# First block: the expert-weight loads into the staging buffer `raw` move from the SP queue to the GpSimd queue

A Trainium2 kernel in raw Bass, reviewed for correctness before it was run.

## The reference

~~~python
import numpy as np
import jax
import jax.numpy as jnp
def _softmax(x, axis=-1):
    return jax.nn.softmax(x, axis=axis)
def _gelu(x):
    return jax.nn.gelu(x, approximate=True)
def _silu(x):
    return jax.nn.silu(x)
def _sigmoid(x):
    return jax.nn.sigmoid(x)
def _layernorm(x, axis=-1, eps=1e-05):
    m = jnp.mean(x, axis=axis, keepdims=True)
    v = jnp.var(x, axis=axis, keepdims=True)
    return (x - m) / jnp.sqrt(v + eps)
def _scatter_add(tgt, idx, src, axis=0):
    return tgt.at[idx].add(src)
def _segment_sum(src, seg, n):
    return jax.ops.segment_sum(src, seg, n)
kernel_name = 'mk_prb_d1_jaxref_r8_7519e2'
def setup_inputs(seed: int=0):
    np.random.seed(seed)
    _w = jnp.asarray
    def _L0_attn_setup():
        import jax, jax.numpy as jnp
        import numpy as np
        import math
        D_MODEL = 128
        N_HEADS = 16
        D_K = D_MODEL // N_HEADS
        BATCH = 4
        SEQ = 256
        TRAINING_PROGRESS = 0.25
        CONVERGENCE_PHASE = 0.5
        TENSION = abs(1.0 - 1.0)
        def _pos_encoding(seq_len, d, yellow):
            phase_mod = 0.1 * math.sin(2.0 * math.pi * TRAINING_PROGRESS)
            i_even = jnp.arange(0, d, 2, dtype=jnp.float32)
            denom = jnp.power(10000.0, 2.0 * i_even / d) * (1.0 + yellow * phase_mod)
            pos = jnp.arange(seq_len, dtype=jnp.float32)
            ang = pos[:, None] / denom[None, :]
            pe = jnp.zeros((seq_len, d), jnp.float32)
            pe = pe.at[:, 0::2].set(jnp.sin(ang))
            pe = pe.at[:, 1::2].set(jnp.cos(ang))
            return pe
        key = jax.random.key(seed)
        ks = jax.random.split(key, 8)
        x = jax.random.normal(ks[0], (BATCH, SEQ, D_MODEL), dtype=jnp.float32)
        rby = jax.random.uniform(ks[1], (3,), dtype=jnp.float32)
        s = 0.02
        Wq = jax.random.normal(ks[2], (D_MODEL, D_MODEL), dtype=jnp.float32) * s
        Wk = jax.random.normal(ks[3], (D_MODEL, D_MODEL), dtype=jnp.float32) * s
        Wv = jax.random.normal(ks[4], (D_MODEL, D_MODEL), dtype=jnp.float32) * s
        Wo = jax.random.normal(ks[5], (D_MODEL, D_MODEL), dtype=jnp.float32) * s
        bq = jnp.zeros((D_MODEL,), jnp.float32)
        bk = jnp.zeros((D_MODEL,), jnp.float32)
        bv = jnp.zeros((D_MODEL,), jnp.float32)
        bo = jnp.zeros((D_MODEL,), jnp.float32)
        ln_gamma = jnp.ones((D_MODEL,), jnp.float32)
        ln_beta = jnp.zeros((D_MODEL,), jnp.float32)
        return {'x': x, 'rby': rby, 'Wq': Wq, 'bq': bq, 'Wk': Wk, 'bk': bk, 'Wv': Wv, 'bv': bv, 'Wo': Wo, 'bo': bo, 'ln_gamma': ln_gamma, 'ln_beta': ln_beta}
    _L0_attn_in = _L0_attn_setup()
    def _L0_ffn_setup():
        import jax, jax.numpy as jnp
        import numpy as np
        HIDDEN = 128
        FFN = 4 * HIDDEN
        NUM_EXPERTS = 8
        TOP_K = 2
        B, S = (4, 256)
        key = jax.random.key(seed)
        ks = jax.random.split(key, 7)
        scale = 0.02
        return {'x': jax.random.normal(ks[0], (B, S, HIDDEN), dtype=jnp.float32), 'gate_w': jax.random.normal(ks[1], (HIDDEN, NUM_EXPERTS), dtype=jnp.float32) * scale, 'gate_b': jnp.zeros((NUM_EXPERTS,), dtype=jnp.float32), 'w1': jax.random.normal(ks[2], (NUM_EXPERTS, HIDDEN, FFN), dtype=jnp.float32) * scale, 'b1': jnp.zeros((NUM_EXPERTS, FFN), dtype=jnp.float32), 'w2': jax.random.normal(ks[3], (NUM_EXPERTS, FFN, HIDDEN), dtype=jnp.float32) * scale, 'b2': jnp.zeros((NUM_EXPERTS, HIDDEN), dtype=jnp.float32)}
    _L0_ffn_in = _L0_ffn_setup()
    _d = {'L0_attn_x': _L0_attn_in['x'], 'L0_attn_rby': _L0_attn_in['rby'], 'L0_attn_Wq': _L0_attn_in['Wq'], 'L0_attn_bq': _L0_attn_in['bq'], 'L0_attn_Wk': _L0_attn_in['Wk'], 'L0_attn_bk': _L0_attn_in['bk'], 'L0_attn_Wv': _L0_attn_in['Wv'], 'L0_attn_bv': _L0_attn_in['bv'], 'L0_attn_Wo': _L0_attn_in['Wo'], 'L0_attn_bo': _L0_attn_in['bo'], 'L0_attn_ln_gamma': _L0_attn_in['ln_gamma'], 'L0_attn_ln_beta': _L0_attn_in['ln_beta'], 'L0_ffn_gate_w': _L0_ffn_in['gate_w'], 'L0_ffn_gate_b': _L0_ffn_in['gate_b'], 'L0_ffn_w1': _L0_ffn_in['w1'], 'L0_ffn_b1': _L0_ffn_in['b1'], 'L0_ffn_w2': _L0_ffn_in['w2'], 'L0_ffn_b2': _L0_ffn_in['b2']}
    _x0 = _d['L0_attn_x']
    _d['L0_attn_x'] = jax.random.normal(jax.random.fold_in(jax.random.key(seed), 1), (4, 1024, 128), dtype=_x0.dtype)
    del _x0
    return _d
def reference(L0_attn_x, L0_attn_rby, L0_attn_Wq, L0_attn_bq, L0_attn_Wk, L0_attn_bk, L0_attn_Wv, L0_attn_bv, L0_attn_Wo, L0_attn_bo, L0_attn_ln_gamma, L0_attn_ln_beta, L0_ffn_gate_w, L0_ffn_gate_b, L0_ffn_w1, L0_ffn_b1, L0_ffn_w2, L0_ffn_b2):
    def _L0_attn_ref(x, rby, Wq, bq, Wk, bk, Wv, bv, Wo, bo, ln_gamma, ln_beta):
        import jax, jax.numpy as jnp
        import numpy as np
        import math
        D_MODEL = 128
        N_HEADS = 16
        D_K = D_MODEL // N_HEADS
        BATCH = 4
        SEQ = 256
        TRAINING_PROGRESS = 0.25
        CONVERGENCE_PHASE = 0.5
        TENSION = abs(1.0 - 1.0)
        def _pos_encoding(seq_len, d, yellow):
            phase_mod = 0.1 * math.sin(2.0 * math.pi * TRAINING_PROGRESS)
            i_even = jnp.arange(0, d, 2, dtype=jnp.float32)
            denom = jnp.power(10000.0, 2.0 * i_even / d) * (1.0 + yellow * phase_mod)
            pos = jnp.arange(seq_len, dtype=jnp.float32)
            ang = pos[:, None] / denom[None, :]
            pe = jnp.zeros((seq_len, d), jnp.float32)
            pe = pe.at[:, 0::2].set(jnp.sin(ang))
            pe = pe.at[:, 1::2].set(jnp.cos(ang))
            return pe
        B, S, d = x.shape
        red, blue, yellow = (rby[0], rby[1], rby[2])
        x = x + _pos_encoding(S, d, yellow)[None, :, :]
        def proj(W, b):
            return (x @ W.T + b).reshape(B, S, N_HEADS, D_K).transpose(0, 2, 1, 3)
        Q, K, V = (proj(Wq, bq), proj(Wk, bk), proj(Wv, bv))
        scale = jnp.sqrt(D_K * (1.0 + TENSION * red))
        logits = jnp.einsum('bhqd,bhkd->bhqk', Q, K) / scale
        scale_matrix = 1.0 + red * 0.1 + blue * 0.05 + yellow * 0.15
        logits = logits * scale_matrix
        attn = jax.nn.softmax(logits, axis=-1)
        eps_adaptive = 0.1 * math.sin(2.0 * math.pi * CONVERGENCE_PHASE)
        out = jnp.einsum('bhqk,bhkd->bhqd', attn, V) * (1.0 + yellow * eps_adaptive)
        out = out.transpose(0, 2, 1, 3).reshape(B, S, d)
        out = out @ Wo.T + bo
        x = x + out
        mean = jnp.mean(x, axis=-1, keepdims=True)
        var = jnp.var(x, axis=-1, keepdims=True)
        eps_rby = 1e-05 * (1.0 + blue * 0.1)
        gamma_rby = ln_gamma * (1.0 + red * 0.1 + yellow * 0.05)
        normalized = (x - mean) / jnp.sqrt(var + eps_rby)
        return normalized * gamma_rby + ln_beta
    def _L0_ffn_ref(x, gate_w, gate_b, w1, b1, w2, b2):
        import jax, jax.numpy as jnp
        import numpy as np
        HIDDEN = 128
        FFN = 4 * HIDDEN
        NUM_EXPERTS = 8
        TOP_K = 2
        B, S = (4, 256)
        b, s, h = x.shape
        xt = x.reshape(b * s, h)
        probs = jax.nn.softmax(xt @ gate_w + gate_b, axis=-1)
        _, idx = jax.lax.top_k(probs, TOP_K)
        one_hot = jax.nn.one_hot(idx, NUM_EXPERTS, dtype=xt.dtype)
        mask = (one_hot.sum(axis=1) > 0).astype(xt.dtype)
        h1 = jax.nn.relu(jnp.einsum('th,ehf->etf', xt, w1) + b1[:, None, :])
        out_e = jnp.einsum('etf,efh->eth', h1, w2) + b2[:, None, :]
        out = jnp.einsum('eth,te->th', out_e, mask)
        return out.reshape(b, s, h)
    x = L0_attn_x
    xn = _layernorm(x, axis=-1)
    x = x + _L0_attn_ref(xn, L0_attn_rby, L0_attn_Wq, L0_attn_bq, L0_attn_Wk, L0_attn_bk, L0_attn_Wv, L0_attn_bv, L0_attn_Wo, L0_attn_bo, L0_attn_ln_gamma, L0_attn_ln_beta) + _L0_ffn_ref(xn, L0_ffn_gate_w, L0_ffn_gate_b, L0_ffn_w1, L0_ffn_b1, L0_ffn_w2, L0_ffn_b2)
    return x
_drawn_inputs = setup_inputs
def setup_inputs(seed=0):
    import zlib
    import numpy as np
    out = dict(_drawn_inputs(seed))
    spreads = {'L0_attn_bq': (0.0, 0.8),
     'L0_attn_bk': (0.0, 0.8),
     'L0_attn_bv': (0.0, 0.787),
     'L0_attn_bo': (0.0, 0.1),
     'L0_attn_ln_gamma': (1.0, 0.2),
     'L0_attn_ln_beta': (0.0, 0.1),
     'L0_ffn_gate_b': (0.0, 0.1),
     'L0_ffn_b1': (0.0, 0.371),
     'L0_ffn_b2': (0.0, 0.1)}
    factors = {'L0_attn_Wq': 8.0, 'L0_attn_Wk': 8.0, 'L0_attn_Wv': 4.215, 'L0_attn_Wo': 3.356}
    for name, (base, spread) in spreads.items():
        noise = np.random.default_rng([zlib.crc32(name.encode()), seed]).standard_normal(out[name].shape)
        drawn = base * np.exp(spread * noise) if base else spread * noise
        out[name] = jnp.asarray(drawn.astype(out[name].dtype))
    for name, factor in factors.items():
        out[name] = (out[name] * factor).astype(out[name].dtype)
    return out
~~~

## The kernel before

This version passed the check below.

Parts that the change does not touch are left out, as marked.

~~~python
from contextlib import ExitStack
import concourse.bass as bass
from concourse import mybir
F32 = mybir.dt.float32
BF16 = mybir.dt.bfloat16
F32R = mybir.dt.float32r
ALU = mybir.AluOpType
ACT = mybir.ActivationFunctionType
AX_X = mybir.AxisListType.X
P = 128
B, S, D = 4, 1024, 128
H, DK = 16, 8
NT = S // P
E, F = 8, 512
FT = F // P
CH = 512
NC = S // CH
U = 4
NG = H // U
NU = B * NG
NW = NU * NC
PARTS = 3
PROD = PARTS * PARTS * DK
KR = 96
KR2 = KR + PARTS
RING = 4
HALF = 2 * S
ITEMS = 16
LEAD = 3
PI = 3.14159265358979
PI_DOWN = 3.1415925
TILES = E * FT
CHUNKS = B * NC
LAG = 2
PARTS_STORES = PARTS * NG * 16
TAIL_STEPS = 16
TENSION = abs(1.0 - 1.0)
PHASE = 0.1
EPS_ADAPTIVE = 0.1 * 1.2246467991473532e-16
ROUND = 1.5 * 2.0 ** 23
TWO_PI_HI = 6.28125
TWO_PI_LO = 6.283185307179586 - 6.28125
# ... lines 43 to 62 left out
def build(nc, x, rby, wqT, bq, wkT, bk, wvT, bv, woT, bo, gamma, beta, gate_w, gate_b, w1, b1T, w2, b2T,
          ident_in, freq, pos, rank_in, out):
    with ExitStack() as whole:
        def sb(ctx, name, shape, dt=F32):
            return ctx.enter_context(nc.sbuf_tensor(name, shape, dt))
        def sem(name):
            return whole.enter_context(nc.semaphore(name))
        qk_parts = nc.dram_tensor("qk_parts", (2, NU, PARTS, DK, U, S), BF16, kind="Internal").ap()
        mask_rows = nc.dram_tensor("mask_rows", (B, E, S), BF16, kind="Internal").ap()
        xp_rows = nc.dram_tensor("xp_rows", (B, S, D), F32, kind="Internal").ap()
        attn_sums = nc.dram_tensor("attn_sums", (2, B, P, S), F32, kind="Internal").ap()
        bank = whole.enter_context(nc.psum_tensor("bank", [P, 8, CH], F32))
        X = sb(whole, "X", [P, B * NT, D])
        V = sb(whole, "V", [P, B * NT, D])
# ... lines 77 to 84 left out
        weights_in = sem("weights_in")
        experts_in = sem("experts_in")
        x_in = [sem(f"x_in{b}") for b in range(B)]
        setup_done = sem("setup_done")
# ... lines 89 to 129 left out
        high_ready = sem("high_ready")
        low_ready = sem("low_ready")
        hid_ready = sem("hid_ready")
        hid_relu = sem("hid_relu")
# ... lines 134 to 176 left out
        with ExitStack() as experts:
# ... lines 178 to 183 left out
            XTH = sb(experts, "XTH", [P, B * S], F32R)
            XTL = sb(experts, "XTL", [P, B * S], F32R)
            with ExitStack() as one:
# ... lines 187 to 192 left out
                posc = sb(one, "posc", [P, NT])
                ang = sb(one, "ang", [P, NT, D // 2])
                turns_ = sb(one, "turns_", [P, NT, D // 2])
                pe_ = sb(one, "pe_", [P, NT, D])
                bn = sb(one, "bn", [P, B * NT, 6])
                mean_var = sb(one, "mean_var", [P, B * NT, 2])
                stat = sb(one, "stat", [P, 3, B * NT])
                var, std, rstd = (stat[:, i, :] for i in range(3))
                xc = sb(one, "xc", [P, NT, D])
                xs = sb(one, "xs", [P, NT, D])
                xnT = sb(one, "xnT", [P, S])
                xpT = sb(one, "xpT", [P, S])
                q32 = sb(one, "q32", [P, S])
                k32 = sb(one, "k32", [P, S])
                parts = sb(one, "parts", [P, 2, PARTS, S], BF16)
                gate = sb(one, "gate", [P, 8, NT, E])
                few = sb(one, "few", [P, 8, NT])
                order = sb(one, "order", [P, E])
                mask = sb(one, "mask", [P, NT, E])
                maskT = sb(one, "maskT", [E, S], BF16)
                raw = sb(one, "raw", [P, 2, E // B, F])
                half_sin = turns_
                def tiles(t, b):
                    return t[:, bass.ds(b * NT, NT), :]
                def spread(t):
                    return t.unsqueeze(2).to_broadcast([P, NT, E])
                ranks = order[:].unsqueeze(1).to_broadcast([P, NT, E])
                with nc.Block() as block:
                    @block.sync
                    def _(sp):
                        xv = x.rearrange("b (t p) d -> p (b t) d", p=P)
                        for b in range(B):
                            sp.dma_start(X[:, b * NT:(b + 1) * NT, :], xv[:, b * NT:(b + 1) * NT, :]).then_inc(x_in[b], 16)
                        for dst, src in ((ident[:], ident_in), (gw[:], gate_w), (wq[:], wqT), (wk[:], wkT), (wv[:], wvT)):
                            sp.dma_start(dst, src).then_inc(weights_in, 16)
                        for dst, src in ((B1[:], b1T), (B2[:], b2T), (wo[:], woT)):
                            sp.dma_start(dst, src).then_inc(late_in, 16)
                        def store_mask(b):
                            sp.wait_ge(maskT_ready, b + 1)
                            sp.dma_start(mask_rows[bass.ds(b, 1)].rearrange("o e s -> (o e) s"),
                                         maskT[:]).then_inc(mask_stored, 16)
                        def move(b, first=False):
                            if not first:
                                sp.wait_ge(low_ready, 2 * b)
                            pair = bass.ds(b * (E // B), E // B)
                            sp.dma_start(raw[:, 0], w1[pair].rearrange("e d f -> d e f")).then_inc(experts_in, 16)
                            for i in range(E // B):
                                sp.dma_start(raw[:, 1, i, :].rearrange("p (t d) -> p t d", d=D),
                                             w2[bass.ds(b * (E // B) + i, 1)].rearrange(
                                                 "o (t p) d -> p (o t) d", p=P)).then_inc(experts_in, 16)
                            sp.wait_ge(xp_ready, b + 1)
                            sp.dma_start(xp_rows[bass.ds(b, 1)].rearrange("o (t p) d -> p (o t) d", p=P),
                                         xs[:]).then_inc(xp_stored, 16)
                            if not first:
                                store_mask(b - 1)
                            for m, ready, stored in ((0, q_parts, q_stored), (1, k_parts, k_stored)):
                                sp.wait_ge(ready, b + 1)
                                for n in range(PARTS):
                                    for g in range(NG):
                                        rows = slice(g * U * DK, (g + 1) * U * DK)
                                        sp.dma_start(qk_parts[m, bass.ds(b * NG + g, 1), n].rearrange(
                                            "o d u s -> u (o d) s"), parts[rows, m, n, :]).then_inc(stored, 16)
                        move(0, first=True)
                        with sp.Fori(1, B) as b:
                            move(b)
                        store_mask(B - 1)
                        sp.wait_ge(late_in, 3 * 16)
                        sp.wait_ge(xp_stored, B * 16)
                        sp.wait_ge(mask_stored, B * 16)
                        sp.wait_ge(q_stored, B * PARTS_STORES)
                        sp.wait_ge(k_stored, B * PARTS_STORES)
                    @block.scalar
                    def _(act):
                        for dst, src in ((coef[:, 0:3], row(rby)), (rden[:], row(freq)), (posc[:], pos),
                                         (gam_row[:], row(gamma)), (beta_row[:], row(beta)), (bo_row[:], row(bo)),
                                         (bv_row[:], row(bv)), (gb_row[:], row(gate_b)), (order[:], row(rank_in)),
                                         (bqk[:, 0:1], bq), (bqk[:, 1:2], bk)):
                            act.dma_start(dst, src).then_inc(vectors_in, 16)
                        act.wait_ge(setup_done, 1)
                        nc.scalar.activation(ROOT, DEN2, ACT.Sqrt).then_inc(root_ready, 1)
                        act.wait_ge(angle_ready, 1)
                        nc.scalar.activation(pe_[:, :, 0:D:2], ang[:], ACT.Sin).then_inc(sine_ready, 1)
                        nc.scalar.activation(half_sin[:], ang[:], ACT.Sin, scale=0.5).then_inc(sine_ready, 1)
                        act.wait_ge(var_ready, 1)
                        nc.scalar.activation(std, var, ACT.Sqrt).then_inc(std_ready, 1)
                        def take_mask(b, first=False):
                            if not first:
                                act.wait_ge(mask_stored, b * 16)
                            act.wait_ge(mask_turned, b + 1)
                            nc.scalar.copy(maskT[:], bank[0:E, 4:6, :].rearrange("p c s -> p (c s)")).then_inc(maskT_ready, 1)
                        def front(b, first=False, second=False):
                            if not first:
                                act.wait_ge(gate_ready, b)
                                act.wait_ge(xn_split, b)
                            act.wait_ge(xn_turned, b + 1)
                            nc.scalar.copy(xnT[:], two_banks(0)).then_inc(xnT_ready, 1)
                            nc.scalar.copy(XTH[:, bass.ds(b * S, S)], two_banks(0)).then_inc(xnT_ready, 1)
                            act.wait_ge(xp_turned, b + 1)
                            nc.scalar.copy(xpT[:], two_banks(2)).then_inc(xpT_ready, 1)
                            if not first:
                                take_mask(b - 1, first=second)
                            if not first:
                                act.wait_ge(low_ready, 2 * b)
                            act.wait_ge(experts_in, b * (3 * 16) + 3 * 16)
                            pair = bass.ds(b * (E // B), E // B)
                            nc.scalar.copy(W1H[:, pair, :], raw[:, 0]).then_inc(high_ready, 1)
                            nc.scalar.copy(W2H[:, pair, :], raw[:, 1]).then_inc(high_ready, 1)
                            act.wait_ge(prob_in, b + 1)
                            nc.scalar.activation(gate[:, 2], gate[:, 1], ACT.Exp).then_inc(prob_exp, 1)
                            act.wait_ge(q_scaled, 1)
                            if not first:
                                act.wait_ge(q_parts, b)
                                act.wait_ge(q_stored, b * PARTS_STORES)
# ... lines 306 to 308 left out
                            nc.scalar.activation(parts[:, 0, 0, :], two_banks(4), ACT.Identity, bias=bqk[:, 0:1],
                                                 scale=QSCALE).then_inc(q_read, 1)
                            if not first:
                                act.wait_ge(k_parts, b)
                                act.wait_ge(k_stored, b * PARTS_STORES)
# ... lines 314 to 327 left out
                    def _(dve):
# ... lines 329 to 381 left out
                        def normalise(b, first=False):
                            if not first:
                                dve.wait_ge(xn_turned, b)
                                dve.wait_ge(xp_ready, b)
                            at = bass.ds(b * NT, NT)
                            v.tensor_tensor(xc[:], tiles(X, b), mean_var[:, at, 0:1].to_broadcast([P, NT, D]),
                                            ALU.subtract).then_inc(centred, 1)
# ... lines 389 to 391 left out
                        GATE_STEPS = 16
                        def front(b, first=False, ahead=True):
                            dve.wait_ge(xnT_ready, 2 * b + 2)
                            v.tensor_tensor(XTL[:, bass.ds(b * S, S)], xnT[:], XTH[:, bass.ds(b * S, S)].bitcast(F32),
                                            ALU.subtract).then_inc(xn_split, 1)
                            dve.wait_ge(gate_ready, b + 1)
                            ch.link(v.tensor_tensor(gate[:, 0], bank[:, 7, 0:NT * E].rearrange("p (t e) -> p t e", e=E),
                                                    gb_row[:].unsqueeze(1).to_broadcast([P, NT, E]), ALU.add))
                            ch.link(v.tensor_reduce(few[:, 0], gate[:, 0], AX_X, ALU.max))
                            v.tensor_tensor(gate[:, 1], gate[:, 0], spread(few[:, 0]), ALU.subtract).then_inc(prob_in, 1)
                            if ahead:
                                normalise(b + 1)
                            dve.wait_ge(prob_exp, b + 1)
                            ch.link(v.tensor_reduce(few[:, 1], gate[:, 2], AX_X, ALU.add))
                            ch.link(v.reciprocal(few[:, 1], few[:, 1]))
                            ch.link(v.tensor_tensor(gate[:, 3], gate[:, 2], spread(few[:, 1]), ALU.mult))
                            ch.link(v.tensor_reduce(few[:, 2], gate[:, 3], AX_X, ALU.max))
                            ch.link(v.tensor_tensor(gate[:, 4], gate[:, 3], spread(few[:, 2]), ALU.is_equal))
                            ch.link(v.tensor_tensor(gate[:, 4], gate[:, 4], ranks, ALU.mult))
                            ch.link(v.tensor_reduce(few[:, 3], gate[:, 4], AX_X, ALU.max))
                            ch.link(v.tensor_tensor(gate[:, 5], ranks, spread(few[:, 3]), ALU.is_equal))
                            ch.link(v.scalar_tensor_tensor(gate[:, 3], gate[:, 5], -2.0, gate[:, 3], ALU.mult, ALU.add))
                            ch.link(v.tensor_reduce(few[:, 4], gate[:, 3], AX_X, ALU.max))
                            ch.link(v.tensor_tensor(gate[:, 4], gate[:, 3], spread(few[:, 4]), ALU.is_equal))
                            ch.link(v.tensor_tensor(gate[:, 4], gate[:, 4], ranks, ALU.mult))
                            ch.link(v.tensor_reduce(few[:, 5], gate[:, 4], AX_X, ALU.max))
                            ch.link(v.tensor_tensor(gate[:, 6], ranks, spread(few[:, 5]), ALU.is_equal))
                            if not first:
                                dve.wait_ge(mask_turned, b)
                            v.tensor_tensor(mask[:], gate[:, 5], gate[:, 6], ALU.add).then_inc(mask_ready, 1)
                            dve.wait_ge(v_ready, b + 1)
                            v.tensor_tensor(tiles(V, b), two_banks(2).rearrange("p (t d) -> p t d", d=D),
                                            bv_row[:].unsqueeze(1).to_broadcast([P, NT, D]), ALU.add).then_inc(v_read, 1)
                            dve.wait_ge(q_read, 2 * b + 2)
                            v.tensor_tensor(q32[:], q32[:], parts[:, 0, 0, :], ALU.subtract).then_inc(q_rest, 1)
                            dve.wait_ge(q_second, b + 1)
                            v.tensor_tensor(parts[:, 0, 2, :], q32[:], parts[:, 0, 1, :],
                                            ALU.subtract).then_inc(q_parts, 1)
                        normalise(0, first=True)
                        front(0, first=True)
                        with dve.Fori(1, B - 1) as b:
                            ch.turn(b - 1, GATE_STEPS)
                            front(b)
                            ch.end_turns(B - 2)
                        front(B - 1, ahead=False)
                    @block.gpsimd
                    def _(pool):
                        tt = nc.gpsimd.tensor_tensor
                        def encode(b, first=False):
                            pool.wait_ge(xn_ready, b + 1)
                            if not first:
                                pool.wait_ge(xp_turned, b)
                                pool.wait_ge(xp_stored, b * 16)
                            tt(xs[:], xc[:], pe_[:], ALU.add).then_inc(xp_ready, 1)
                        def front(b, ahead=True):
                            if ahead:
                                encode(b + 1)
                            pool.wait_ge(k_read, 2 * b + 2)
                            tt(k32[:], k32[:], parts[:, 1, 0, :], ALU.subtract).then_inc(k_rest, 1)
                            pool.wait_ge(k_second, b + 1)
                            tt(parts[:, 1, 2, :], k32[:], parts[:, 1, 1, :], ALU.subtract).then_inc(k_parts, 1)
                            pool.wait_ge(high_ready, 2 * b + 2)
                            pair = bass.ds(b * (E // B), E // B)
                            tt(W1L[:, pair, :], raw[:, 0], W1H[:, pair, :].bitcast(F32),
                               ALU.subtract).then_inc(low_ready, 1)
                            tt(W2L[:, pair, :], raw[:, 1], W2H[:, pair, :].bitcast(F32),
                               ALU.subtract).then_inc(low_ready, 1)
                        pool.wait_ge(pe_ready, 1)
                        encode(0, first=True)
                        with pool.Fori(0, B - 1) as b:
                            front(b)
                        front(B - 1, ahead=False)
                    @block.tensor
                    def _(pe):
                        mm, turned = nc.tensor.matmul, nc.tensor.transpose
                        pe.wait_ge(weights_in, 5 * 16)
                        def turn_mask(b):
                            pe.wait_ge(q_read, 2 * b + 2)
                            pe.wait_ge(mask_ready, b + 1)
                            for t in range(NT):
                                last = turned(bank[0:E, 4 + t // 4, (t % 4) * P:(t % 4 + 1) * P], mask[:, t, :], ident[:])
                            last.then_inc(mask_turned, 1)
                        def front(b, first=False):
                            if not first:
                                pe.wait_ge(k_read, 2 * b)
                            pe.wait_ge(xn_ready, b + 1)
                            for t in range(NT):
                                last = turned(bank[:, t // 4, (t % 4) * P:(t % 4 + 1) * P], xc[:, t, :], ident[:])
                            last.then_inc(xn_turned, 1)
                            if not first:
                                pe.wait_ge(v_read, b)
                            pe.wait_ge(xp_ready, b + 1)
                            for t in range(NT):
                                last = turned(bank[:, 2 + t // 4, (t % 4) * P:(t % 4 + 1) * P], xs[:, t, :], ident[:])
                            last.then_inc(xp_turned, 1)
                            if not first:
                                turn_mask(b - 1)
                            pe.wait_ge(xnT_ready, 2 * b + 2)
                            for t in range(NT):
                                last = mm(bank[:, 7, t * E:(t + 1) * E], xnT[:, t * P:(t + 1) * P], gw[:], start=True, stop=True)
                            last.then_inc(gate_ready, 1)
                            pe.wait_ge(xpT_ready, b + 1)
                            if not first:
                                pe.wait_ge(maskT_ready, b)
                            for c in range(NC):
                                last = mm(bank[:, 4 + c, :], wq[:], xpT[:, c * CH:(c + 1) * CH], start=True, stop=True)
                            last.then_inc(q_ready, 1)
                            for c in range(NC):
                                last = mm(bank[:, c, :], wk[:], xpT[:, c * CH:(c + 1) * CH], start=True, stop=True)
                            last.then_inc(k_ready, 1)
# ... lines 502 to 509 left out
            HIDDEN = (0, 1, 6, 7)
            CREDIT_SPLIT, CREDIT_USED, CREDIT_RELU, CREDIT_SUM, CREDIT_BASE = 2, 4, 8, 2, 1
            with ExitStack() as one:
                mask_all = sb(one, "mask_all", [P, 2, E, CH], BF16)
                hid = sb(one, "hid", [P, 2, CH])
                HH = sb(one, "HH", [P, FT, CH], F32R)
                HL = sb(one, "HL", [P, FT, CH], F32R)
                masked = sb(one, "masked", [P, 2, CH])
                acc = sb(one, "acc", [P, CH])
                with nc.Block() as block:
                    @block.sync
                    def _(sp):
                        def load_mask(c):
                            b, half = c >> 1, c & 1
                            if not isinstance(c, int):
                                b = b & (B - 1)
                                sp.compute_val(b)
# ... lines 527 to 529 left out
                            elif c:
                                sp.wait_ge(mask_spread, c * 16)
                            sp.dma_start(mask_all[:, bass.ds(half, 1)].rearrange("p o e s -> p (o e) s"),
                                         mask_rows[bass.ds(b, 1), :, bass.ds(half * CH, CH)].rearrange(
                                             "o e s -> (o e) s").partition_broadcast(P)).then_inc(mask_spread, 16)
                        load_mask(0)
# ... lines 536 to 552 left out
                    def _(dve):
# ... lines 554 to 564 left out
                        def take(c, e, first=False):
                            n = c * E + e
                            dve.wait_ge(hid_used, n * FT + FT + CREDIT_USED)
                            if e == 0:
                                dve.wait_ge(mask_spread, c * 16 + 16)
                                if not first:
                                    dve.wait_ge(acc_turned, c)
                            dst = acc[:] if e == 0 else masked[:, e % 2, :]
                            v.scalar_tensor_tensor(dst, bank[:, 2 + e % 2, :], B2[:, e:e + 1],
                                                   mask_all[:, bass.ds(c & 1, 1), e, :].rearrange("p o s -> p (o s)"),
                                                   ALU.add, ALU.mult).then_inc(sum_read, 1)
                        def add(c, e):
# ... lines 577 to 580 left out
                        def give(c):
                            dve.wait_ge(acc_turned, c + 1)
                            xt = X[:, bass.ds(c * (NT // NC), NT // NC), :]
                            v.tensor_tensor(xt, xt, bank[:, 5, :].rearrange("p (t d) -> p t d", d=D),
                                            ALU.add).then_inc(base_ready, 1)
                        def chunk(c, first=False):
                            for j in range(TILES):
# ... lines 588 to 591 left out
                                if j % FT == 3 and e > 1:
                                    add(c, e - 1)
                                if not first and j == 2:
                                    take(c - 1, E - 1)
                                if not first and j == 3:
                                    add(c - 1, E - 1)
                                if not first and j == 7:
                                    give(c - 1)
                        dve.wait_ge(beta_added, B)
# ... lines 601 to 606 left out
                    @block.gpsimd
                    def _(pool):
                        for b in range(B):
                            xt = X[:, b * NT:(b + 1) * NT, :]
# ... lines 611 to 613 left out
                    def _(pe):
                        mm, turned = nc.tensor.matmul, nc.tensor.transpose
                        def first_weights(c, j):
                            e, t, n = j // FT, j % FT, c * TILES + j
                            pe.wait_ge(hid_relu, 2 * (n - 3) + CREDIT_RELU)
                            dst, cols, at = bank[:, HIDDEN[t], :], slice(t * P, (t + 1) * P), bass.ds(c * CH, CH)
                            mm(dst, W1H[:, e, cols], XTH[:, at], start=True, stop=False)
                            mm(dst, W1H[:, e, cols], XTL[:, at], start=False, stop=False)
# ... lines 622 to 638 left out
                        def chunk(c, first=False):
                            for j in range(TILES):
                                first_weights(c, j)
                                if j >= LAG:
                                    second_weights(c, j - LAG)
                                elif not first:
                                    second_weights(c - 1, TILES + j - LAG)
                                if j == 5 and not first:
                                    turn(c - 1)
                        chunk(0, first=True)
# ... lines 649 to 653 left out
        STEPS = NT
        MIDDLE = NW - LEAD - 1
        assert MIDDLE % 2 == 0
        TURNED = 2
        NARROW = (4, 5, 7)
        WIDE = (4, 5, 7, 0)
        def logits_bank(t, u, wide):
            return bank[:, WIDE[u] if wide else NARROW[(t * U + u) % len(NARROW)], :]
        CREDIT_AV, CREDIT_EXP, CREDIT_ITEM, CREDIT_PAIR, CREDIT_TURNED = STEPS, 2, 2, 1, 1
        CREDIT_MAX, CREDIT_SUMS = PARTS * 16, 2 * U * 16
        UC = U * S
        LOADS = 2 * PARTS
        CREDIT_UNIT = LOADS * 16
        with ExitStack() as two:
            QS = sb(two, "QS", [KR2, RING * UC], BF16)
            KS = sb(two, "KS", [KR2, RING * UC], BF16)
            probs = sb(two, "probs", [P, 2, U, CH])
            VS = sb(two, "VS", [P, STEPS, U, 32])
# ... lines 672 to 680 left out
            with nc.Block() as block:
                @block.sync
                def _(sp):
                    def ahead(*values):
                        for value in values:
                            if not isinstance(value, int):
                                sp.compute_val(value)
                    def load_unit(u):
                        slot = u & (RING - 1)
                        ahead(slot)
                        cols = bass.ds(slot * UC, UC)
                        sp.wait_ge(unit_in, u * (LOADS * 16) + CREDIT_UNIT)
                        for i in range(PARTS):
                            rows = slice(i * PARTS * DK, (i + 1) * PARTS * DK)
                            sp.dma_start(KS[rows, cols], qk_parts[1, bass.ds(u, 1)].rearrange(
                                "o n d u s -> (o n d) (u s)")).then_inc(unit_in, 16)
                            q = qk_parts[0, bass.ds(u, 1), i].rearrange("o d u s -> (o d) (u s)")
                            sp.dma_start(QS[rows, cols], q.unsqueeze(0).to_broadcast([PARTS, DK, UC])).then_inc(unit_in, 16)
                    def load_max(v):
                        slot = v & (2 * RING - 1)
                        ahead(slot)
                        sp.wait_ge(maxT_parts, v + 2)
                        sp.wait_ge(max_in, v * (PARTS * 16) + CREDIT_MAX)
                        for n in range(PARTS):
                            sp.dma_start(QS[KR + n:KR + n + 1, bass.ds(slot * HALF, HALF)],
                                         max_parts[:, n, :]).then_inc(max_in, 16)
                    def store_sums(w):
                        b, g, c = (w >> 3) & (B - 1), (w >> 1) & (NG - 1), w & (NC - 1)
                        ahead(b, g, c)
                        sp.wait_ge(sums_out, w + 1 + CREDIT_PAIR)
                        sp.wait_ge(sums_stored, w * (U * 16) + CREDIT_SUMS)
                        for u in range(U):
                            dst = attn_sums[:, bass.ds(b, 1), bass.ds(g * (U * DK) + u * DK, DK), bass.ds(c * CH, CH)]
                            sp.dma_start(dst.rearrange("m o d q -> (m o) d q"),
                                         sums[32 * u:32 * u + 2 * DK, bass.ds(c, 1), :]).then_inc(sums_stored, 16)
                    with sp.Fori(0, RING) as u:
                        load_unit(u)
# ... lines 718 to 720 left out
                    with sp.Fori(0, NU - RING) as u:
                        store_sums(2 * u)
                        load_max(2 * u + (LEAD + 1))
                        store_sums(2 * u + 1)
                        ahead((u + RING) & (RING - 1))
                        sp.wait_ge(av_done, u * (NC * STEPS) + (NC * STEPS + CREDIT_AV))
                        load_unit(u + RING)
# ... lines 728 to 735 left out
                def _(pe):
                    mm = nc.tensor.matmul
                    def max_item(i, v, turned=None):
# ... lines 739 to 745 left out
                        for c in range(NC):
                            last = mm(bank[:, 2 * (i % 2) + c, :], QS[0:KR, bass.ds(at + tile * P, P)],
                                      KS[0:KR, bass.ds(at + c * CH, CH)], start=True, stop=True)
                        last.then_inc(item_ready, 1)
                    def turn_max(v, items):
# ... lines 751 to 754 left out
                    def logits(w, t, u, wide=False, after_narrow=False):
# ... lines 756 to 762 left out
                        at = ((w >> 1) & (RING - 1)) * UC + u * S
                        mm(logits_bank(t, u, wide), KS[:, bass.ds(at + t * P, P)],
                           QS[:, bass.ds(at + (w & 1) * CH, CH)], start=True, stop=True).then_inc(logits_ready, 1)
                    def product(w, t):
                        if t == 0:
# ... lines 768 to 773 left out
                        last.then_inc(av_done, 1)
                    def pair(w, items=True, turn=True, before=True):
                        wide = dict(wide=not items, after_narrow=turn)
                        if not items and turn:
                            pe.wait_ge(item_read, NW * ITEMS + CREDIT_ITEM)
                        def last_product(t):
# ... lines 780 to 783 left out
                        for t in range(STEPS):
# ... lines 785 to 793 left out
                            logits(w, t, 3, **wide)
                            if not items:
                                last_product(t)
                            if items:
# ... lines 798 to 802 left out
                    with pe.Fori(1, LEAD) as v:
                        for i in range(ITEMS):
                            max_item(i, v, turned=5)
                            if i == 3:
                                turn_max(v - 1, 4)
                    pair(0, before=False)
                    with pe.Fori(0, MIDDLE // 2) as i:
                        pair(2 * i + 1)
                        pair(2 * i + 2)
                    pair(NW - LEAD, items=False)
                    with pe.Fori(NW - LEAD + 1, NW) as w:
                        pair(w, items=False, turn=False)
                    product(NW - 1, STEPS - 1)
                @block.scalar
                def _(act):
# ... lines 818 to 831 left out
                    def take_sums(w):
                        act.wait_ge(av_done, w * STEPS + (STEPS + CREDIT_AV))
                        act.wait_ge(sums_stored, w * (U * 16) + CREDIT_SUMS - U * 16)
                        nc.scalar.copy(sums[:, bass.ds(w & 1, 1), :].rearrange("p o q -> p (o q)"),
                                       bank[:, 6, :]).then_inc(sums_out, 1)
                    def exponentials(w, wide=False, turn=True, before=True):
# ... lines 838 to 883 left out
                @block.gpsimd
                def _(pool):
                    ch = Chain(pool, pool_chain)
                    def stage_v(u, t):
                        pool.wait_ge(av_done, u * (NC * STEPS) + (t + 1))
                        pool.wait_ge(ones_set, 1)
                        at = bass.ds(((u >> 2) & (B - 1)) * NT + t, 1)
                        nc.gpsimd.tensor_copy(VS[:, t, :, 0:DK],
                                              V[:, at, bass.ds((u & (NG - 1)) * (U * DK), U * DK)].rearrange(
                                                  "p o (u d) -> p (o u) d", d=DK)).then_inc(v_staged, 1)
                    def split_max(v):
                        pool.wait_ge(maxT_ready, v + 1 + CREDIT_TURNED)
                        pool.wait_ge(max_in, v * (PARTS * 16) + CREDIT_MAX)
                        pool.wait_ge(ones_set, 1)
                        ch.link(nc.gpsimd.tensor_tensor(max_parts[:, 0, :], maxT[:], zeros[:], ALU.add))
                        ch.link(nc.gpsimd.tensor_tensor(max_rest[:], maxT[:], max_parts[:, 0, :], ALU.subtract))
# ... lines 900 to 917 left out
        with ExitStack() as three:
            numer = sb(three, "numer", [P, B, S])
            denom = sb(three, "denom", [P, B, S])
            XP = sb(three, "XP", [P, B * NT, D])
# ... lines 922 to 927 left out
            with nc.Block() as block:
# ... lines 929 to 1012 left out
                @block.gpsimd
                def _(pool):
                    tt = nc.gpsimd.tensor_tensor
                    def residual(b):
                        pool.wait_ge(tail_xp[b], 16)
                        xp = XP[:, b * NT:(b + 1) * NT, :]
                        tt(xp, xp, bo_row[:].unsqueeze(1).to_broadcast([P, NT, D]), ALU.add).then_inc(xpb_ready, 1)
                    residual(0)
                    residual(1)
                    for b in range(B):
                        if b + 2 < B:
                            residual(b + 2)
                        if b >= 2:
                            pool.wait_ge(result_out, (b - 1) * 16)
                        pool.wait_ge(gam_done, b + 1)
                        tt(result[:, b % 2], y[:, b % 2], X[:, b * NT:(b + 1) * NT, :], ALU.add).then_inc(result_ready, 1)
def kernel(**inputs):
# ... lines 1030 to 1051 left out
    for name, a in laid.items():
        arrays[f"in_{name}"] = np.ascontiguousarray(a)
        args.append(nc.dram_tensor(f"in_{name}", arrays[f"in_{name}"].shape, mybir.dt.from_np(a.dtype),
                                   kind="ExternalInput").ap())
    out = nc.dram_tensor("out_0", (B, S, D), F32, kind="ExternalOutput").ap()
# ... lines 1057 to 1059 left out
~~~

## The change

The change takes the loads of `w1` and `w2` into `raw` out of the sync engine's `move(b)`, so that they no longer sit in the same in-order stream as the many stores of Q/K parts, masks and encoded rows. The GpSimd engine is the last reader of `raw`, so it now issues the next pair's loads as soon as its own low-part subtractions are done. Trip 0 is issued at the top of the GpSimd program, and each `front(b)` with `ahead` set issues trip `b + 1`. The semaphores `experts_in`, `high_ready` and `low_ready` keep their meaning and their counts.

~~~diff
--- before.py
+++ after.py
@@ -231,16 +231,8 @@
                             sp.wait_ge(maskT_ready, b + 1)
                             sp.dma_start(mask_rows[bass.ds(b, 1)].rearrange("o e s -> (o e) s"),
                                          maskT[:]).then_inc(mask_stored, 16)
                         def move(b, first=False):
-                            if not first:
-                                sp.wait_ge(low_ready, 2 * b)
-                            pair = bass.ds(b * (E // B), E // B)
-                            sp.dma_start(raw[:, 0], w1[pair].rearrange("e d f -> d e f")).then_inc(experts_in, 16)
-                            for i in range(E // B):
-                                sp.dma_start(raw[:, 1, i, :].rearrange("p (t d) -> p t d", d=D),
-                                             w2[bass.ds(b * (E // B) + i, 1)].rearrange(
-                                                 "o (t p) d -> p (o t) d", p=P)).then_inc(experts_in, 16)
                             sp.wait_ge(xp_ready, b + 1)
                             sp.dma_start(xp_rows[bass.ds(b, 1)].rearrange("o (t p) d -> p (o t) d", p=P),
                                          xs[:]).then_inc(xp_stored, 16)
                             if not first:
@@ -436,8 +428,17 @@
                         front(B - 1, ahead=False)
                     @block.gpsimd
                     def _(pool):
                         tt = nc.gpsimd.tensor_tensor
+                        def load_weights(b):
+                            if not isinstance(b, int):
+                                pool.wait_ge(low_ready, 2 * b)
+                            pair = bass.ds(b * (E // B), E // B)
+                            pool.dma_start(raw[:, 0], w1[pair].rearrange("e d f -> d e f")).then_inc(experts_in, 16)
+                            for i in range(E // B):
+                                pool.dma_start(raw[:, 1, i, :].rearrange("p (t d) -> p t d", d=D),
+                                               w2[bass.ds(b * (E // B) + i, 1)].rearrange(
+                                                   "o (t p) d -> p (o t) d", p=P)).then_inc(experts_in, 16)
                         def encode(b, first=False):
                             pool.wait_ge(xn_ready, b + 1)
                             if not first:
                                 pool.wait_ge(xp_turned, b)
@@ -455,8 +456,11 @@
                             tt(W1L[:, pair, :], raw[:, 0], W1H[:, pair, :].bitcast(F32),
                                ALU.subtract).then_inc(low_ready, 1)
                             tt(W2L[:, pair, :], raw[:, 1], W2H[:, pair, :].bitcast(F32),
                                ALU.subtract).then_inc(low_ready, 1)
+                            if ahead:
+                                load_weights(b + 1)
+                        load_weights(0)
                         pool.wait_ge(pe_ready, 1)
                         encode(0, first=True)
                         with pool.Fori(0, B - 1) as b:
                             front(b)
~~~

## The check

The check is the build for the chip, then a run in the instruction-level simulator with its race detector on. The run must end, and the outputs must be finite and agree with the reference within bounds. The ways it can end:

A. it passes
B. a data race: two accesses to the same memory (SBUF, PSUM or DRAM) that nothing orders, a PSUM bank conflict among them
C. a semaphore race: a wait that different increments can meet, or an increment or clear that is not ordered with a wait and can change what the wait sees
D. deadlock or hang: instructions wait on each other for ever, whether the build finds the cycle, the simulator stops, or the run times out
E. NaN or inf turns up in an output or on the way
F. wrong values: finite, but they differ from the reference by more than the check allows
G. a read of memory that was never written or still holds another tile's data, or an access out of bounds
H. the build refuses the kernel: no space, an operand or instruction that the hardware rules do not allow, or a check of the builder such as low-precision accumulation
I. the chip stops the program with an error

## The review, before the run

**`raw` (SBUF staging).** DMA writes it. ScalarE reads it for `W1H` and `W2H`, and GpSimd reads it for `W1L` and `W2L`.
- Read after write: ScalarE waits `act.wait_ge(experts_in, b * (3 * 16) + 3 * 16)`. GpSimd reads after `pool.wait_ge(high_ready, 2 * b + 2)`, which follows that wait.
- Write after read: `load_weights(b + 1)` stands after the two subtractions and waits `pool.wait_ge(low_ready, 2 * b)` with its own argument. For loop trip b the value is 2(b+1), exactly the count after both subtractions of trip b. ScalarE's reads are covered because GpSimd has already passed `high_ready` 2b+2 in program order.
- Program order alone would not close this for the race detector. The explicit semaphore wait does.

**The `isinstance(b, int)` guard.** The only integer call is `load_weights(0)`, where `raw` has had no reader. The loop passes a symbolic `b + 1`, so the wait is emitted there. The peeled `front(B - 1, ahead=False)` issues no load. Trips issued are 0, then 1, 2, 3 from `Fori(0, B - 1)`: four in all, each once.

**`experts_in` counts.** Each trip makes one `w1` DMA and E // B = 2 `w2` DMAs, so 48 per trip. The waits are 48, 96, 144 and 192, and the total is 192. Trip b+1's increments start only after ScalarE's wait for trip b: wait, then `high_ready`, then `low_ready`, then the load. No partial completion of a later trip can therefore satisfy an earlier wait. The Trainium skill's page on DMA warns of DMAs sharing one semaphore. Here the three of one trip share it, but only the full sum is waited for.

**What SP lost.** `move(b)` no longer waits on `low_ready`.
- The `xs` store still waits `xp_ready` b+1, and `encode(b + 1)` waits `xp_stored` before it overwrites `xs`.
- The mask store waits `maskT_ready`.
- The part stores wait `q_parts` and `k_parts`, and ScalarE waits `q_stored` and `k_stored` before it reuses `parts`.
- `xp_ready` cannot run past SP's wait, since the next encode needs SP's store.

None of these used the removed wait as cover.

**Deadlock.** ScalarE's `front(b)` needs load b, which GpSimd issues at the end of `front(b-1)`. That end needs `high_ready` 2b from ScalarE's `front(b-1)`. In GpSimd's `front(b)`, `encode(b + 1)` comes after load b and needs the `xp` store of trip b. SP makes that store after `k_parts` of trip b-1, which GpSimd produced before load b. The chain always goes back one trip, so there is no cycle. `load_weights(0)` stands before `pool.wait_ge(pe_ready, 1)` and blocks on nothing.

**End of block.** ScalarE consumes the full 192 before its last copies, so no load outlives `raw`.

**Shapes, dtypes, bounds.** The access patterns are the same as before. The largest expert index is 3·2+1 = 7 of 8. Source and `raw` are both fp32, so nothing casts. `raw[:, 1, i, :]` splits into 4 × 128 to match `(t p) d`. The numerics are unchanged.

**Least trust: the software descriptor path.** No other GpSimd DMA is visible, so this is the first use of that queue, with a register-held DRAM offset.
- Descriptor load is small. `w1` has 256 runs of 2 KiB and each `w2` DMA has 512 runs of 512 B. That is about 1280 per trip, or 80 per engine, and about 320 per engine over all trips.
- A 16 KiB-per-partition carveout holds about 1024 16-byte descriptors in each partition.
- SBUF: `X`, `V`, `XTH`, `XTL` and, taken at 16 KiB each, the four expert-weight tensors make 128 KiB. The visible scratch is about 54 KiB and the small constants a few more. That stays under the roughly 208 KiB the SBUF page leaves after the carveout.
- The builder call is not shown, so a reduced carveout cannot be excluded.
- VectorE's 2-port modes may delay descriptor generation, which affects time only.

Chances: A 89%, B 2%, C 2%, D 2%, E 0.5%, F 1%, G 0.5%, H 2.5%, I 0.5%.

Forecast: A

## The result

The version passed the check.

## Which parts matter

Each of these was run through the same check:

- the change without its part at lines 235 to 242 (from `if not first:`) of the kernel before: failed with a data race ("RaceCondition: Single-core race (core 0) / WRITE(raw) without proper synchronization with prior op WRITE(raw) that updates experts_in to 16, but this WRITE only waited on experts_in >= 0. Both are SDMA packets (numbered per (queue, engine) ring, over the whole run, in the order their producers registered them): prior is packets on SWDGE queue 0 (qPoolDynamic) engines 0,1,2,3,4,5,6,7,8,9,10,11,12,13,14,15 (#0 on engine 0); current is packets on HWDGE queue of SP (qSPDynamicHW) engines 0,1,2,3,4,5,6,7,8,9,10,11,12,13,14,15 (#12 on engine 0): different DMA ")
- the change without its part at lines 459 to 459 (from `pool.wait_ge(pe_ready, 1)`) of the kernel before: deadlocked ("DeadlockException: Deadlock detected! / simulate(): machine quiescent with 23 timeline(s) still parked — deadlock: /   core 0 I-278: parked on SemWait { wait: SyncWait { sync_type: semaphore, id: 102, ant_name: Some("experts_in"), wait_mode: sem_ge_imm, wait_value: Some(48), wait_reg: None }, receive_overhead_ns: 8 }")

## Why

The version holds because the loads of `raw` have one issuer, every trip is issued once, and each overwrite waits for the last reader.

**One issuer.** Deleting the loads from SP's `move` is a necessary half of the move. With that deletion left out, the run failed with "RaceCondition: Single-core race (core 0) / WRITE(raw) without proper synchronization with prior op WRITE(raw) that updates experts_in to 16". The prior write was on qPoolDynamic and the current one on qSPDynamicHW, and the latter "only waited on experts_in >= 0". This fits trip 0, where `move(0, first=True)` skips its wait and `load_weights(0)` has none. Two issuers would also put 96 into `experts_in` per trip, so a mixture of both sets could meet ScalarE's first wait of 48. The report stops before that matters.

**The call sites.** The second reduced version lacks the part in front of `pool.wait_ge(pe_ready, 1)`. That part holds three lines: `if ahead:`, `load_weights(b + 1)` and `load_weights(0)`. Without them `load_weights` is defined and never called, while SP's loads are gone. The simulator parked an instruction on `experts_in` with `wait_value: Some(48)`. The printed wait of that value is ScalarE's `act.wait_ge(experts_in, b * (3 * 16) + 3 * 16)` in `front(0)`, which stands before the copies into `W1H` and `W2H`. GpSimd's subtractions come later in the data flow, behind `high_ready`. This is a wait without a producer, not a cycle between two holders.

**Counts.** A trip makes one `w1` load and two `w2` loads, so 48. Trip 0 comes from the direct call and trips 1, 2 and 3 from `pool.Fori(0, B - 1)`. The total of 192 is the last value ScalarE waits for.

**Reuse of `raw`.** For loop trip b, `load_weights(b + 1)` evaluates `pool.wait_ge(low_ready, 2 * b)` with its own argument, so it waits for 2(b+1). Both subtractions of trip b have then finished. ScalarE's reads are covered too, since GpSimd passed `pool.wait_ge(high_ready, 2 * b + 2)` before subtracting. A call placed ahead of the subtractions would leave GpSimd waiting for its own later instructions. Dropping the wait would leave the DMA's overwrite of `raw` unordered, for the race detector, with the subtractions that read it. Both slips: not run.

**The guard.** `if not isinstance(b, int)` tests the argument's type, not the trip. It is right here because the only integer argument is 0. A Python loop over the trips would pass integers 1 to 3 and lose every reuse wait. Without `ahead=False` on the last `front`, the argument would be the integer 4, unguarded and past the eight experts. Not run.

**What SP gave up.** Its stores keep their own waits: `xp_ready`, `maskT_ready`, `q_parts` and `k_parts`. The pass, with the race detector on, agrees that none of them leaned on the removed `low_ready` wait.

The evidence does not settle whether the move saves time. No run isolates the `low_ready` wait or the guard.

## On a chip

The pass leaves open how the software descriptor path behaves on silicon. The Trainium skill's "Debugging Trainium Hangs" lists too many descriptors for the Pool queue's SBUF carveout as a cause of hangs; the count here, about 1280 read and as many write descriptors per trip, is small but rests only on the code. No chip run is shown.

## The review in hindsight

The forecast was right. The deciding step was working out the reuse wait with the callee's own argument: "For loop trip b the value is 2(b+1), exactly the count after both subtractions of trip b", together with the count of four trips at 48 each. The two reduced versions bear on the issuers and the calls, not on the reuse wait: a second issuer races, and missing call sites leave the wait for 48 unmet.

Two points are loose, and neither changed the outcome. The visible scratch was put at "about 54 KiB and the small constants a few more"; the printed shapes of that block add up to about 58 KiB per partition: `parts` takes 12, `raw` 8, and `pe_`, `xc`, `xs`, `xnT`, `xpT`, `q32` and `k32` 4 each. With the 128 KiB above it, this still fits under 208 KiB. The review also accepted the `isinstance` guard for its present callers without saying that a Python loop over the trips would lose the reuse waits.

## What to carry to other kernels

When loads move from one engine's queue to another, check that the old issuer is gone and that the new one issues every trip, the first included. The runs above show a data race for the first omission and, with all the new calls missing, a wait that nothing meets. Evaluate a helper's wait with the argument the caller really passes, and compare the number with the count after the last reader of the buffer, and check that every other reader is ordered before that one.
